# A change to a kernel

A Trainium2 kernel in raw Bass for eight cores. Each change is traced through the code before it is run; then its result is given, and at the end why.

## The inputs

The reference program's inputs, by name, type and shape, before any split over the cores:

~~~text
L0_attn_x: float32 [8, 512, 128]
L0_attn_W_DKV: float32 [128, 32]
L0_attn_W_UK: float32 [32, 128]
L0_attn_W_UV: float32 [32, 128]
L0_attn_W_UQ: float32 [128, 128]
L0_attn_W_O: float32 [128, 128]
L0_ffn_U1: float32 [128, 32]
L0_ffn_V1: float32 [32, 512]
L0_ffn_b1: float32 [512]
L0_ffn_U2: float32 [512, 32]
L0_ffn_V2: float32 [32, 128]
L0_ffn_b2: float32 [128]
L1_attn_W_A: float32 [128, 128]
L1_attn_W_B: float32 [128, 128]
L1_attn_W_C: float32 [128, 128]
L1_ffn_w_gate: int32 [384, 128]
L1_ffn_w_up: int32 [384, 128]
L1_ffn_w_down: int32 [128, 384]
~~~

## The kernel

This version passes the check below. Parts that the changes do not touch are left out, as marked.

~~~python
from contextlib import ExitStack
import numpy as np
import concourse.bass as bass
import concourse.mybir as mybir
F32 = mybir.dt.float32
BF16 = mybir.dt.bfloat16
I32 = mybir.dt.int32
ALU = mybir.AluOpType
ACT = mybir.ActivationFunctionType
AX_X = mybir.AxisListType.X
NCORES = 8
P = 128
SEQ = 512
BLK = SEQ // P
HEADS, HD = 16, 8
HH = HEADS // 2
HPQ = 4
QUADS = HEADS // HPQ
LAT = RANK = 32
FF = 512
FC = FF // P
HID = 384
HC = HID // P
SCALE = 1.0 / HD ** 0.5
PRODUCTS = ((0, 0), (0, 1), (1, 0), (1, 1), (0, 2), (2, 0))
PARTS = 3
MAX_ROW = 64
DIRECT = (0, 3)
MASKED = -1e30
EPS_LN = 1e-5
EPS_NORM = 1e-12
POWER_ITERS = 10
KRYLOV = POWER_ITERS + 2
NORMS = 2 * POWER_ITERS + 1
GAIN = 12.0
DEQUANT = 1.0 / 127.0
LEVELS = (7, 8, 9, 9)
POWERS = max(LEVELS) - 1
PAD = P // 2
LATE = 5
ONES_BF16_PAIR = float(np.array([0x3F803F80], np.uint32).view(np.float32)[0])
C_DKV, C_UKV, C_U1, C_V1, C_END = 0, P, 3 * P, 4 * P, 4 * P + FF
TILES = [(j, h, 1, P * (BLK - j)) for j in (0, 1) for h in range(4)]
TILES += [(2, 0, 2, 2 * P), (2, 2, 2, 2 * P), (3, 0, 4, P)]
NT = len(TILES)
NTILES = NT * QUADS
P_OFF = [0]
for _j in range(BLK):
    P_OFF.append(P_OFF[-1] + HPQ * P * (BLK - _j))
S1_ORDER = (10, 0, 1, 4, 5, 8, 2, 3, 6, 7, 9)
S2_ORDER = ((0, 1, 4, 5, 8, 2, 3, 6, 7, 9, 10),) + (QUADS - 1) * (tuple(range(NT)),)
S1_TILES_OF_PAIR = (6, 11)
NEGATIONS = ((0, 0), (0, 1), (1, 0), (2, 0), (3, 0), (3, 1))
WARM_START, WARM_FOLD, WARM_ROWS, WARM_ROWS_2 = 5, 1, 6, 2
MISC = [("spectral", 1), ("spectral", 2), ("spectral", 3), ("spectral", 4), ("spectral", 5), ("max_t", 0, 0),
        ("max_t", 0, 1), ("max_t", 1, 0), ("spectral", 6), ("max_t", 2, 0), ("ctx_t", 0), ("max_t", 3, 0),
        ("max_t", 3, 1), ("ctx_t", 1), ("spectral", 7), ("ctx_t", 2), ("power", 0), ("power", 1), ("power", 2),
        ("power", 3), ("power", 4), ("power", 5), ("power", 6), ("power", 7)]
def misc_filled(*what):
    return sum(use[0] != "power" for use in MISC[:MISC.index(what) + 1])
def misc_freed(*what):
    return sum(use[0] != "power" and not (use[0] == "max_t" and use[1] in DIRECT) for use in MISC[:MISC.index(what) + 1])
def last_max(n):
    return ("max_t", n, 1 if n in DIRECT else 0)
def s1_tile_of(k):
    n, p = divmod(k, NT)
    return (n,) + TILES[S1_ORDER[p]]
def s2_tile_of(k):
    n, p = divmod(k, NT)
    return (n,) + TILES[S2_ORDER[n][p]]
def exps_of_block(n, j):
    return NT * n + 1 + max(p for p, t in enumerate(S2_ORDER[n]) if TILES[t][0] == j)
def freed_before(k):
    return max(0, k - 2)
def build_program():
    nc = bass.Bass("TRN2", target_bir_lowering=False)
    def inp(name, shape, dt=F32):
        return nc.dram_tensor(name, shape, dt, kind="ExternalInput").ap()
    xT_in = inp("xT_in", [P, SEQ])
    wq_in = inp("wq_in", [P, P])
    w32_in = inp("w32_in", [LAT, C_END])
    wabc_in = inp("wabc_in", [P, 6, P])
    wo_in = inp("wo_in", [P, P])
    b1_in = inp("b1_in", [P, FC])
    u2_in = inp("u2_in", [P, FC, RANK])
    v2_in = inp("v2_in", [P, P])
    b2_in = inp("b2_in", [P, 1])
    wi_in = inp("wi_in", [P, 3 * HC, P], I32)
    out = nc.dram_tensor("out", [P, BLK, P], F32, kind="ExternalOutput").ap()
    with ExitStack() as ctx:
        def sb(name, shape, dt=F32):
            return ctx.enter_context(nc.sbuf_tensor(name, shape, dt))
        def sem(name):
            return ctx.enter_context(nc.semaphore(name))
        bank_s1 = ctx.enter_context(nc.psum_tensor("bank_s1", [P, 3, 512], F32))
        bank_s2 = ctx.enter_context(nc.psum_tensor("bank_s2", [P, 3, 512], F32))
        bank_ctx = ctx.enter_context(nc.psum_tensor("bank_ctx", [P, 512], F32))
        misc = ctx.enter_context(nc.psum_tensor("bank_misc", [P, 512], F32))
        misc_bf = misc[:, :].bitcast(BF16)
        ones = sb("ones", [P, P])
        ident = sb("ident", [P, P])
        ident_bf = sb("ident_bf", [P, P], BF16)
        causal = sb("causal", [P, P], BF16)
# ... lines 104 to 137 left out
        rfro = sb("rfro", [P, 3])
        rfro_p = sb("rfro_p", [3, 1])
        gain = sb("gain", [3, 1])
        root_gain = sb("root_gain", [3, 1])
        eps_scaled = sb("eps_scaled", [3, 1])
        m1 = sb("m1", [P, 3, P])
        m2 = sb("m2", [P, 3, P])
        m4 = sb("m4", [P, 3, P])
        us = sb("us", [P, 3, KRYLOV])
        moments_sb = sb("moments_sb", [P, 3, NORMS])
        nsq = sb("nsq", [3, NORMS])
        nrm = sb("nrm", [3, NORMS])
        scales = sb("scales", [3, NORMS])
        sig = sb("sig", [3, 4])
        dsig = sb("dsig", [3, 3])
        rsig = sb("rsig", [P, 3])
        wn = sb("wn", [P, 4, P])
        pw = sb("pw", [P, POWERS, 2, P])
        xn = sb("xn", [P, 4, BLK, P])
        x_t = sb("x_t", [P, 3, BLK, P])
        x_b = sb("x_b", [P, BLK, P])
        stats = sb("stats", [P, 4, BLK, 6])
        mv = sb("mv", [P, 4, BLK, 2])
        var_eps = sb("var_eps", [P, 4, BLK])
        rstd = sb("rstd", [P, 4, BLK])
        hid = sb("hid", [P, BLK, FC, P])
        low_rank = sb("low_rank", [P, BLK, P])
        h_sb = sb("h_sb", [P, max(LEVELS) + 1, PAD + SEQ])
        sil = sb("sil", [P, BLK, HC, P])
        hid2 = sb("hid2", [P, BLK, HC, P])
        scratch = sb("scratch", [P, 2])
        s_x = sem("x_transposed_loaded")
        s_wq = sem("query_weights_loaded")
        s_w32 = sem("low_rank_weights_loaded")
        s_w32b = sem("mlp_weights_loaded")
        s_wabc = sem("recurrence_weights_loaded")
        s_late = sem("late_inputs_loaded")
        s_const = sem("pool_constants_set")
        s_causalT = sem("transposed_mask_set")
        s_zero = sem("score_operands_preset")
        s_vset = sem("vector_constants_set")
        s_fold = sem("weights_folded")
        s_folded = sem("folds_copied")
        s_qkv = sem("queries_keys_values_done")
        s_hi = sem("high_parts_ready")
        s_mid = sem("middle_parts_ready")
        s_low = sem("low_parts_ready")
        s_rest = sem("rests_ready")
        s_v = sem("values_copied")
        s_rows = [sem(f"score_rows_of_half_{half}_placed") for half in range(2)]
        s_rows_pool = [sem(f"score_rows_of_half_{half}_placed_by_pool") for half in range(2)]
        s_pad = sem("state_padding_zeroed")
        s_wi = sem("integer_weights_loaded")
        s_wf = sem("integer_weights_scaled")
        s_sp = sem("spectral_steps_done")
        s_se = sem("spectral_steps_copied")
        s_sa = sem("spectral_squares_copied")
        s_warm = sem("warm_operand_set")
        s_dv = sem("spectral_vector_ops")
        s_mo = sem("spectral_products_ready")
        s_po = sem("spectral_pool_ops")
        s_sig = sem("inverse_sigmas_ready")
        s_wn = sem("matrices_normalised")
        s_pwd = sem("powers_done")
        s_pw = sem("powers_copied")
        s_mf = sem("misc_filled")
        s_mr = sem("misc_freed")
        s_s1 = sem("s1_tiles_done")
        s_max = sem("s1_tiles_reduced")
        s_nhi = sem("negated_max_high_ready")
        s_nm = sem("negated_max_ready")
        s_mdma = sem("max_rows_placed")
        s_mhead = [sem(f"max_rows_of_head_{h}_placed") for h in range(HPQ)]
        s_s2 = sem("s2_tiles_done")
        s_exp = sem("exp_tiles_done")
        s_msk = sem("prob_blocks_masked")
        s_pv = sem("pv_quads_done")
        s_cx = sem("contexts_copied")
        s_rs = sem("row_sums_inverted")
        s_lct = sem("last_context_halves_transposed")
        s_cn = sem("last_context_halves_normalised")
        s_ct = sem("context_halves_transposed_back")
        s_ctc = sem("context_halves_copied")
        s_y = [sem(f"branch_{k}_done") for k in range(4)]
        s_stats = [sem(f"norm_{k}_stats_ready") for k in range(4)]
        s_aggr = [sem(f"norm_{k}_moments_ready") for k in range(4)]
        s_eps = [sem(f"norm_{k}_variances_ready") for k in range(4)]
        s_root = [sem(f"norm_{k}_inverse_deviations_ready") for k in range(4)]
        s_norm = [sem(f"norm_{k}_done") for k in range(4)]
        s_tp = [sem(f"norm_{k}_transposed") for k in range(3)]
        s_tc = [sem(f"norm_{k}_transpose_copied") for k in range(3)]
        s_xb = sem("first_transposes_biased")
        s_h = sem("hidden_done")
        s_gelu = sem("gelu_done")
        s_lr = sem("low_rank_done")
        s_lrc = sem("low_rank_copied")
        s_in = sem("recurrence_inputs_done")
        s_level = [sem(f"tile_{q}_levels_done") for q in range(4)]
        s_state = [sem(f"tile_{q}_states_ready") for q in range(4)]
        s_gate = sem("gate_done")
        s_up = sem("up_done")
        s_sil = sem("silu_done")
        s_hid2 = sem("hidden2_ready")
        s_out = sem("output_written")
        def rows_of_product(t, half):
            a, b = PRODUCTS[t][0], PARTS + PRODUCTS[t][1]
            return (qk_all[t * HD:(t + 1) * HD, half * HH:(half + 1) * HH, :, :],
                    parts[half * HH * HD:(half + 1) * HH * HD, a:b + 1:b - a, :])
        def direct_rows(h):
            return misc_bf[32 * h:32 * h + 2, 0:SEQ]
        def score_tile(bank, k, heads, cols):
            return bank[:, k % 3, 0:heads * cols].rearrange("p (h c) -> p h c", h=heads)
        B = [bank_s1[:, n, :] for n in range(3)] + [bank_s2[:, n, :] for n in range(3)] + [bank_ctx[:, :], misc[:, :]]
        LAST_CTX, CTX_BACK = (B[0], B[5]), (B[0], B[5])
        BRANCH = ((B[1], B[2], B[3], B[4]),) + 3 * ((B[3], B[4], B[3], B[4]),)
        TRANSPOSED = (B[5], B[6])
        HIDDEN, LOW_RANK, POWER = (B[0], B[1]), B[2], B[7]
        STATE = (B[0], B[1], B[2], B[7])
        GATE, UP = (B[0], B[2]), (B[1], B[7])
        def state(level, q, back=0):
            first = PAD + q * P - back
            return h_sb[:, level, first:first + P]
        block = ctx.enter_context(nc.Block())
        @block.sync
        def _(sp):
            sp.dma_start(w32[:, 0:C_U1], w32_in[:, 0:C_U1]).then_inc(s_w32, 16)
            sp.dma_start(wq[:, :], wq_in).then_inc(s_wq, 16)
            sp.dma_start(w32[:, C_U1:C_END], w32_in[:, C_U1:C_END]).then_inc(s_w32b, 16)
            sp.wait_ge(s_zero, 2)
            for t, ready, count in ((0, s_hi, 2), (2, s_mid, 1), (1, s_mid, 2), (4, s_low, 2)):
                sp.wait_ge(ready, count)
                dst, src = rows_of_product(t, 0)
                sp.dma_start(dst, src).then_inc(s_rows[0], 16)
            for t in (0, 2, 1, 5, 4):
                dst, src = rows_of_product(t, 1)
                sp.dma_start(dst, src).then_inc(s_rows[1], 16)
            sp.dma_start(wi[:, :, :], wi_in).then_inc(s_wi, 16)
            sp.dma_start(wo[:, :], wo_in).then_inc(s_late, 16)
            sp.dma_start(u2[:, :, :], u2_in).then_inc(s_late, 16)
            sp.dma_start(v2[:, :], v2_in).then_inc(s_late, 16)
            sp.dma_start(b1[:, :], b1_in).then_inc(s_late, 16)
            sp.dma_start(b2[:, :], b2_in).then_inc(s_late, 16)
            for n in range(QUADS):
                if n not in DIRECT:
                    sp.wait_ge(s_mr, misc_freed("max_t", n, 0))
                    sp.dma_start(q_all[MAX_ROW:MAX_ROW + 2, HPQ * n:HPQ * n + HPQ, :], max_rows[:, :]).then_inc(s_mdma, 16)
            for i in range(BLK):
                sp.wait_ge(s_norm[3], i + 1)
                sp.dma_start(out[:, i, :], xn[:, 3, i, :]).then_inc(s_out, 16)
            sp.wait_ge(s_out, 16 * BLK)
        @block.gpsimd
        def _(pool):
            nc.gpsimd.memset(ones[:, :], 1.0).then_inc(s_const, 1)
            nc.gpsimd.memset(causal[:, :], 0.0).then_inc(s_const, 1)
            nc.gpsimd.memset(causalT[:, :], 0.0).then_inc(s_causalT, 1)
            nc.gpsimd.affine_select(out=ident[:, :], in_=ones[:, :], compare_op=ALU.is_equal, fill=0.0, base=0,
                                    pattern=[[1, P]], channel_multiplier=-1)._wait_ge(s_const, 2).then_inc(s_const, 1)
            nc.gpsimd.affine_select(out=causal[:, :], in_=causal[:, :], compare_op=ALU.is_ge, fill=MASKED, base=0,
                                    pattern=[[-1, P]], channel_multiplier=1).then_inc(s_const, 1)
            nc.gpsimd.memset(qk_f32[:, :, 1, :], ONES_BF16_PAIR).then_inc(s_zero, 1)
            nc.gpsimd.tensor_copy(ident_bf[:, :], ident[:, :])._wait_ge(s_const, 3).then_inc(s_const, 1)
            nc.gpsimd.memset(pick[:, :, :], 0.0).then_inc(s_const, 1)
            pool.wait_ge(s_const, 6)
            for i in range(3):
                nc.gpsimd.memset(pick[:, i, i:i + 1], 1.0).then_inc(s_const, 1)
            nc.gpsimd.memset(minus_half[:, :], -0.5).then_inc(s_const, 1)
            nc.gpsimd.memset(halves[:, :], 0.5).then_inc(s_const, 1)
            nc.gpsimd.affine_select(out=causalT[:, :], in_=causalT[:, :], compare_op=ALU.is_ge, fill=MASKED, base=0,
                                    pattern=[[1, P]], channel_multiplier=-1)._wait_ge(s_causalT, 1).then_inc(s_causalT, 1)
            pool.wait_ge(s_zero, 2)
            pool.wait_ge(s_mid, 2)
            for half in range(2):
                dst, src = rows_of_product(3, half)
                pool.dma_start(dst, src).then_inc(s_rows_pool[half], 16)
            nc.gpsimd.memset(h_sb[:, :, 0:PAD], 0.0).then_inc(s_pad, 1)
            pool.wait_ge(s_se, 2)
            nc.gpsimd.tensor_tensor(root_gain[:, :], gain[:, :], halves[:, 0:1], ALU.pow)._wait_ge(s_const, 11).then_inc(s_po, 1)
            nc.gpsimd.tensor_scalar(eps_scaled[:, :], root_gain[:, :], EPS_NORM, None, ALU.mult)._wait_ge(s_po, 1).then_inc(s_po, 1)
            def odd_products():
                nc.gpsimd.tensor_tensor(moments_sb[:, :, 0:NORMS:2], us[:, :, 0:KRYLOV - 1], us[:, :, 1:KRYLOV], ALU.mult)._wait_ge(s_mr, misc_freed("spectral", 5)).then_inc(s_mo, 1)
            def even_products():
                nc.gpsimd.tensor_tensor(moments_sb[:, :, 1:NORMS:2], us[:, :, 1:KRYLOV - 1], us[:, :, 1:KRYLOV - 1], ALU.mult)._wait_ge(s_mr, misc_freed("spectral", 5)).then_inc(s_mo, 1)
            def roots():
                nc.gpsimd.tensor_tensor(nrm[:, :], nsq[:, :], halves[:, :], ALU.pow)._wait_ge(s_mr, misc_freed("spectral", 6)).then_inc(s_po, 1)
            def scale(k):
                before = ones[0:3, 0:1] if k == 0 else scales[:, k - 1:k]
                nc.gpsimd.tensor_scalar(scales[:, k:k + 1], before, eps_scaled[:, :], nrm[:, k:k + 1],
                                        ALU.mult, ALU.add)._wait_ge(s_po, k + 3).then_inc(s_po, 1)
            def sigma(step):
                if step == 0:
                    nc.gpsimd.tensor_tensor(sig[:, 0:1], scales[:, NORMS - 2:NORMS - 1], scales[:, NORMS - 1:NORMS],
                                            ALU.mult)._wait_ge(s_po, NORMS + 3).then_inc(s_sig, 1)
                elif step == 1:
                    nc.gpsimd.tensor_scalar(sig[:, 2:3], sig[:, 0:1], sig[:, 1:2], root_gain[:, :], ALU.mult, ALU.mult)._wait_ge(s_sig, 2).then_inc(s_sig, 1)
                else:
                    nc.gpsimd.tensor_scalar(dsig[:, :], ident[0:3, 0:3], sig[:, 2:3], None, ALU.mult)._wait_ge(s_sig, 3).then_inc(s_sig, 1)
            def mask(n, j):
                blk = probs[:, n % 2, P_OFF[j]:P_OFF[j + 1]].rearrange("p (h c) -> p h c", h=HPQ)[:, :, 0:P]
                nc.gpsimd.affine_select(out=blk, in_=blk, compare_op=ALU.is_ge, fill=0.0, base=0,
                                        pattern=[[0, HPQ], [1, P]], channel_multiplier=-1)._wait_ge(s_exp, exps_of_block(n, j)).then_inc(s_msk, 1)
            def dequant(c):
                nc.gpsimd.tensor_scalar(wf[:, c, :], wi[:, c, :], DEQUANT, None, ALU.mult)._wait_ge(s_wi, 16).then_inc(s_wf, 1)
            def root(stage, i):
                nc.gpsimd.tensor_tensor(rstd[:, stage, i:i + 1], var_eps[:, stage, i:i + 1], minus_half[:, :],
                                        ALU.pow)._wait_ge(s_eps[stage], i + 1).then_inc(s_root[stage], 1)
            dequant(0); dequant(1); even_products(); odd_products(); dequant(2); dequant(3); dequant(4); dequant(5)
            dequant(6); dequant(7); dequant(8); mask(0, 0); mask(0, 1); mask(0, 2); mask(0, 3); roots(); scale(0)
            scale(1); mask(1, 0); scale(2); scale(3); mask(1, 1); scale(4); mask(1, 2); mask(1, 3); scale(5)
            scale(6); scale(7); scale(8); scale(9); mask(2, 0); scale(10); scale(11); scale(12); scale(13)
            scale(14); mask(2, 1); scale(15); mask(2, 2); scale(16); mask(2, 3); scale(17); scale(18); scale(19)
            scale(20); sigma(0); sigma(1); sigma(2); root(0, 0); root(0, 1); root(0, 2); root(0, 3); root(1, 0)
            root(1, 1); root(1, 2); root(1, 3); root(2, 0); root(2, 1); root(2, 2); root(2, 3); root(3, 0)
            root(3, 1); root(3, 2); root(3, 3)
        @block.scalar
        def _(act):
            act.dma_start(xT[:, :], xT_in).then_inc(s_x, 16)
            act.dma_start(wabc[:, :, :], wabc_in).then_inc(s_wabc, 16)
            def copy(dst, src):
                return nc.scalar.activation(dst, src, ACT.Copy)
            copy(wkv[:, :], bank_s2[:, 0, 0:2 * P])._wait_ge(s_fold, 1).then_inc(s_folded, 1)
            for which in range(2):
                copy(parts[:, PARTS * which, :], bank_s1[:, which, :])._wait_ge(s_qkv, which + 1).then_inc(s_hi, 1)
            for which in range(2):
                copy(parts[:, PARTS * which + 1, :], rest[:, which, :])._wait_ge(s_rest, which + 1).then_inc(s_mid, 1)
            act.wait_ge(s_zero, 2)
            act.wait_ge(s_low, 1)
            dst, src = rows_of_product(5, 0)
            act.dma_start(dst, src).then_inc(s_rows[0], 16)
            act.wait_ge(s_qkv, 3)
            copy(v_aug[:, :, :, 0:HD], bank_s1[:, 2, :].rearrange("p (k h d) -> p k h d", k=BLK, h=HEADS))._wait_ge(s_vset, 1).then_inc(s_v, 1)
            def small(first, width):
                return misc[:, first:first + 3 * width].rearrange("p (i k) -> p i k", i=3)
            def copy_spectral(i):
                act.wait_ge(s_mf, misc_filled("spectral", i))
                if i == 2:
                    copy(us[:, :, 1:2], small(0, 1)).then_inc(s_mr, 1)
                    copy(m2[:, :, :], bank_s2[:, 0, 0:3 * P].rearrange("p (i c) -> p i c", i=3))._wait_ge(s_sp, 1).then_inc(s_sa, 1)
                elif i == 3:
                    copy(us[:, :, 2:4], small(0, 2)).then_inc(s_mr, 1)
                elif i == 4 or i == 5:
                    copy(us[:, :, 4 * i - 12:4 * i - 8], small(0, 4)).then_inc(s_mr, 1)
                elif i == 6:
                    copy(nsq[:, :], misc[0:3, 0:NORMS]).then_inc(s_mr, 1)
                else:
                    copy(rsig[:, :], misc[:, 0:3]).then_inc(s_mr, 1)
            def scale_w(to):
                src, m = ((0, 0), (3, 0), (4, 1), (5, 2))[to]
                nc.scalar.activation(wn[:, to, :], wabc[:, src, :], ACT.Copy, scale=rsig[:, m:m + 1])._wait_ge(s_mr, misc_freed("spectral", 7)).then_inc(s_wn, 1)
            def copy_m4():
                copy(m4[:, :, :], bank_s2[:, 2, 0:3 * P].rearrange("p (i c) -> p i c", i=3))._wait_ge(s_sp, 2).then_inc(s_sa, 1)
            def copy_w1():
                copy(w1[:, :], bank_ctx[:, :])._wait_ge(s_fold, 2).then_inc(s_folded, 1)
            copy_spectral(2)
            def exp(k):
                n, j, h0, heads, cols = s2_tile_of(k)
                if k % NT == 0 and n >= 2:
                    act.wait_ge(s_pv, n - 1)
                dst = probs[:, n % 2, P_OFF[j] + h0 * cols:P_OFF[j] + (h0 + heads) * cols]
                nc.scalar.activation(dst.rearrange("p (h c) -> p h c", h=heads), score_tile(bank_s2, k, heads, cols), ACT.Exp,
                                     scale=SCALE)._wait_ge(s_s2, k + 1).then_inc(s_exp, 1)
            def copy_max(n, h):
                if n in DIRECT:
                    copy(q_all[MAX_ROW:MAX_ROW + 2, HPQ * n + h, :], direct_rows(h))._wait_ge(s_mf, misc_filled("max_t", n, h // 2)).then_inc(s_mhead[h], 1)
                else:
                    if n - 1 not in DIRECT:
                        act.wait_ge(s_mdma, 16)
                    copy(max_rows[:, :], misc_bf[0:2 * HPQ, 0:SEQ])._wait_ge(s_mf, misc_filled("max_t", n, 0)).then_inc(s_mr, 1)
            def copy_ctx(n):
                if n >= 1:
                    act.wait_ge(s_mf, misc_filled("ctx_t", n - 1))
                copy(ctx_sb[:, :], bank_ctx[:, :])._wait_ge(s_pv, n + 1).then_inc(s_cx, 1)
            def copy_last_ctx(half):
                first, end = half * 2 * P, (half + 1) * 2 * P
                act.wait_ge(s_mf, misc_filled("ctx_t", QUADS - 2))
                copy(ctx_sb[:, first:end], bank_ctx[:, first:end])._wait_ge(s_pv, QUADS).then_inc(s_cx, 1)
            def gelu_table():
                nc.scalar.activation(scratch[:, 0:1], ones[:, 0:1], ACT.Gelu_apprx_tanh)._wait_ge(s_const, 1)
            def copy_ctx_back(half):
                copy(ctxT[:, half * 2 * P:(half + 1) * 2 * P], CTX_BACK[half][:, 0:2 * P])._wait_ge(s_ct, half + 1).then_inc(s_ctc, 1)
            def copy_t(stage, i):
                copy(x_t[:, stage, i, :], TRANSPOSED[i % 2][:, 0:P])._wait_ge(s_tp[stage], i + 1).then_inc(s_tc[stage], 1)
            def copy_power(k):
                copy(pw[:, k, :, :], POWER[:, 0:2 * P].rearrange("p (i c) -> p i c", i=2))._wait_ge(s_pwd, k + 1).then_inc(s_pw, 1)
            def gelu(i):
                if i == 0:
                    act.wait_ge(s_late, 16 * LATE)
                for c in range(FC):
                    chunk = nc.scalar.activation(hid[:, i, c, :], HIDDEN[i % 2][:, c * P:(c + 1) * P], ACT.Gelu_apprx_tanh,
                                                 bias=b1[:, c:c + 1]).then_inc(s_gelu, 1)
                    if c == 0:
                        chunk._wait_ge(s_h, i + 1)
            def copy_low(i):
                copy(low_rank[:, i, :], LOW_RANK[:, 0:P])._wait_ge(s_lr, i + 1).then_inc(s_lrc, 1)
            def silu_table():
                nc.scalar.activation(scratch[:, 1:2], ones[:, 0:1], ACT.Silu)
            def copy_input(i):
                copy(state(0, i), STATE[i][:, 0:P])._wait_ge(s_in, i + 1).then_inc(s_state[i], 1)
            def silu(i):
                gate = GATE[i % 2][:, 0:HID].rearrange("p (c n) -> p c n", c=HC)
                nc.scalar.activation(sil[:, i, :, :], gate, ACT.Silu)._wait_ge(s_gate, i + 1).then_inc(s_sil, 1)
# ... lines 438 to 450 left out
        def _(dve):
# ... lines 452 to 458 left out
            for which in range(2):
                v.tensor_tensor(rest[:, which, :], bank_s1[:, which, :], parts[:, PARTS * which, :], ALU.subtract)._wait_ge(s_hi, which + 1).then_inc(s_rest, 1)
            v.reciprocal(rfro[:, :], misc[:, 0:3])._wait_ge(s_mf, misc_filled("spectral", 1)).then_inc(s_dv, 1)
            v.reciprocal(rfro_p[:, :], misc[0:3, 4:5]).then_inc(s_mr, 1)
# ... lines 463 to 468 left out
            def reduce(k):
                n, j, h0, heads, cols = s1_tile_of(k)
                v.tensor_reduce(row_max[:, n % 2, h0:h0 + heads, BLK - 1 - j], score_tile(bank_s1, k, heads, cols),
                                AX_X, ALU.max)._wait_ge(s_s1, k + 1).then_inc(s_max, 1)
            def heads_of(n, pair):
                return slice(2 * pair, 2 * pair + 2) if n in DIRECT else slice(0, HPQ)
            def negate(n, pair):
                hs = heads_of(n, pair)
                if n >= 2:
                    dve.wait_ge(s_mf, misc_filled(*last_max(n - 2)))
                v.tensor_scalar(neg_max[:, n % 2, 0, hs, :], row_max[:, n % 2, hs, :], -1.0, None, ALU.mult)._wait_ge(s_max, NT * n + S1_TILES_OF_PAIR[pair if n in DIRECT else 1]).then_inc(s_nhi, 1)
            def negate_low(n, pair):
                hs = heads_of(n, pair)
                v.scalar_tensor_tensor(out=neg_max[:, n % 2, 1, hs, :], in0=row_max[:, n % 2, hs, :], scalar=-1.0,
                                       in1=neg_max[:, n % 2, 0, hs, :], op0=ALU.mult, op1=ALU.subtract)._wait_ge(s_nhi, NEGATIONS.index((n, pair)) + 1).then_inc(s_nm, 1)
            def copy_max(n, h):
                v.tensor_copy(q_all[MAX_ROW:MAX_ROW + 2, HPQ * n + h, :], direct_rows(h))._wait_ge(s_mf, misc_filled("max_t", n, h // 2)).then_inc(s_mhead[h], 1)
            def sigma_recip():
                v.reciprocal(sig[:, 1:2], nsq[:, NORMS - 1:NORMS])._wait_ge(s_mr, misc_freed("spectral", 6)).then_inc(s_sig, 1)
            def ctx_recip(n):
                c = misc[:, :].rearrange("p (k h c) -> p k h c", k=BLK, h=HPQ)
                v.reciprocal(rsum[:, n % 2, :, :], c[:, :, :, HD])._wait_ge(s_mf, misc_filled("ctx_t", n)).then_inc(s_rs, 1)
            def ctx_norm(n):
                c = misc[:, :].rearrange("p (k h c) -> p k h c", k=BLK, h=HPQ)
                dst = ctx_n[:, :, n * HPQ * HD:(n + 1) * HPQ * HD].rearrange("p k (h d) -> p k h d", h=HPQ)
                v.tensor_tensor(dst, c[:, :, :, 0:HD], rsum[:, n % 2, :, :].unsqueeze(3).to_broadcast([P, BLK, HPQ, HD]),
                                ALU.mult)._wait_ge(s_rs, n + 1).then_inc(s_mr, 1)
            def last_ctx_recip(half):
                c = LAST_CTX[half][:, 0:2 * P].rearrange("p (k h c) -> p k h c", k=2, h=HPQ)
                v.reciprocal(rsum[:, (QUADS - 1) % 2, 2 * half:2 * half + 2, :], c[:, :, :, HD])._wait_ge(s_lct, half + 1).then_inc(s_rs, 1)
            def last_ctx_norm(half):
                n, two = QUADS - 1, slice(2 * half, 2 * half + 2)
                c = LAST_CTX[half][:, 0:2 * P].rearrange("p (k h c) -> p k h c", k=2, h=HPQ)
                dst = ctx_n[:, two, n * HPQ * HD:(n + 1) * HPQ * HD].rearrange("p k (h d) -> p k h d", h=HPQ)
                v.tensor_tensor(dst, c[:, :, :, 0:HD], rsum[:, n % 2, two, :].unsqueeze(3).to_broadcast([P, 2, HPQ, HD]),
                                ALU.mult)._wait_ge(s_rs, n + half + 1).then_inc(s_cn, 1)
            def moments(stage, i):
                v.bn_stats(stats[:, stage, i, :], BRANCH[stage][i][:, 0:P])._wait_ge(s_y[stage], i + 1).then_inc(s_stats[stage], 1)
            def aggr(stage, i):
                v.bn_aggr(mv[:, stage, i, :], stats[:, stage, i, :])._wait_ge(s_stats[stage], i + 1).then_inc(s_aggr[stage], 1)
            def eps(stage, i):
                v.tensor_scalar(var_eps[:, stage, i:i + 1], mv[:, stage, i, 1:2], EPS_LN, None, ALU.add)._wait_ge(s_aggr[stage], i + 1).then_inc(s_eps[stage], 1)
            def norm(stage, i):
                v.tensor_scalar(xn[:, stage, i, :], BRANCH[stage][i][:, 0:P], mv[:, stage, i, 0:1], rstd[:, stage, i:i + 1],
                                ALU.subtract, ALU.mult)._wait_ge(s_root[stage], i + 1).then_inc(s_norm[stage], 1)
            def copy_t(stage, i):
                v.tensor_copy(x_t[:, stage, i, :], TRANSPOSED[i % 2][:, 0:P])._wait_ge(s_tp[stage], i + 1).then_inc(s_tc[stage], 1)
            def copy_b(i):
                if i == 0:
                    dve.wait_ge(s_late, 16 * LATE)
                v.tensor_scalar(x_b[:, i, :], TRANSPOSED[i % 2][:, 0:P], b2[:, :], None, ALU.add)._wait_ge(s_tp[0], i + 1).then_inc(s_xb, 1)
            def copy_power(k):
                v.tensor_copy(pw[:, k, :, :], POWER[:, 0:2 * P].rearrange("p (i c) -> p i c", i=2))._wait_ge(s_pwd, k + 1).then_inc(s_pw, 1)
            def add(k, q):
                v.tensor_tensor(state(k + 1, q), STATE[q][:, 0:P], state(k, q), ALU.add)._wait_ge(s_level[q], k + 1).then_inc(s_state[q], 1)
            def product(i):
                up = UP[i % 2][:, 0:HID].rearrange("p (c n) -> p c n", c=HC)
                dve.wait_ge(s_sil, i + 1)
                v.tensor_tensor(hid2[:, i, :, :], up, sil[:, i, :, :], ALU.mult)._wait_ge(s_up, i + 1).then_inc(s_hid2, 1)
# ... lines 528 to 551 left out
        def _(pe):
            mm, tr = nc.tensor.matmul, nc.tensor.transpose
            def keep_warm(bank, n):
                for _ in range(n):
                    mm(bank, warm[:, :], warm[:, :].unsqueeze(1).to_broadcast([P, BLK, P]), start=True, stop=True)
            pe.wait_ge(s_warm, 1)
            keep_warm(misc[:, :], WARM_START)
            mm(bank_s2[:, 0, 0:2 * P], w32[:, C_DKV:C_DKV + P], w32[:, C_UKV:C_UKV + 2 * P], start=True, stop=True)._wait_ge(s_w32, 16).then_inc(s_fold, 1)
            keep_warm(misc[:, :], WARM_FOLD)
            pe.wait_ge(s_x, 16)
            mm(bank_s1[:, 0, :], wq[:, :], xT[:, :], start=True, stop=True)._wait_ge(s_wq, 16).then_inc(s_qkv, 1)
            mm(bank_s1[:, 1, :], wkv[:, 0:P], xT[:, :], start=True, stop=True)._wait_ge(s_folded, 1).then_inc(s_qkv, 1)
            pe.wait_ge(s_wabc, 16)
            for m in range(3):
# ... lines 566 to 569 left out
            for i in range(BLK):
                last = mm(bank_s1[:, 2, i * P:(i + 1) * P], xT[:, i * P:(i + 1) * P], wkv[:, P:2 * P], start=True, stop=True)
            last.then_inc(s_qkv, 1)
            pe.wait_ge(s_w32b, 16)
            mm(bank_ctx[:, :], w32[:, C_U1:C_U1 + P], w32[:, C_V1:C_V1 + FF], start=True, stop=True).then_inc(s_fold, 1)
            pe.wait_ge(s_rest, 1)
            keep_warm(bank_s1[:, 0, :], WARM_ROWS)
            def use_misc(*what):
                if MISC.index(what) > 0:
                    last = MISC[MISC.index(what) - 1]
                    if last[0] == "power":
                        pe.wait_ge(s_pw, last[1] + 1)
                    elif last[0] == "max_t" and last[1] in DIRECT:
                        for h in () if what == ("max_t", last[1], 1) else range(2 + 2 * last[2]):
                            pe.wait_ge(s_mhead[h], DIRECT.index(last[1]) + 1)
                    else:
                        pe.wait_ge(s_mr, misc_freed(*last))
            def spectral(i):
                use_misc("spectral", i)
                def next_powers(matrix, first, width):
                    for m in range(3):
                        last = mm(misc[:, m * width:(m + 1) * width], matrix[:, m, :], us[:, m, first:first + width],
                                  start=True, stop=True)
                    last.then_inc(s_mf, 1)
                if i == 2:
                    pe.wait_ge(s_se, 1)
                    pe.wait_ge(s_folded, 1)
                    pe.wait_ge(s_vset, 2)
                    next_powers(m1, 0, 1)
                    for m in range(3):
                        last = mm(bank_s2[:, 0, m * P:(m + 1) * P], m1[:, m, :], m1[:, m, :], start=True, stop=True)
                    last.then_inc(s_sp, 1)
                elif i == 3:
                    pe.wait_ge(s_sa, 1)
                    next_powers(m2, 0, 2)
                    for m in range(3):
                        last = mm(bank_s2[:, 2, m * P:(m + 1) * P], m2[:, m, :], m2[:, m, :], start=True, stop=True)
                    last.then_inc(s_sp, 1)
                elif i == 4 or i == 5:
                    pe.wait_ge(s_sa, 2)
                    next_powers(m4, 4 * i - 16, 4)
                elif i == 6:
                    pe.wait_ge(s_mo, 2)
                    pe.wait_ge(s_const, 9)
                    for m in range(3):
                        last = mm(misc[0:3, 0:NORMS], pick[:, m, :], moments_sb[:, m, :], start=(m == 0), stop=(m == 2))
                    last.then_inc(s_mf, 1)
                else:
                    mm(misc[:, 0:3], ones[0:3, :], dsig[:, :], start=True, stop=True)._wait_ge(s_sig, 4).then_inc(s_mf, 1)
            def s1(k):
                n, j, h0, heads, cols = s1_tile_of(k)
                if k == 0 or k == NTILES // 2:
                    half = k // (NTILES // 2)
                    pe.wait_ge(s_rows[half], 16 * (len(PRODUCTS) - 1))
                    pe.wait_ge(s_rows_pool[half], 16)
                if k == 0:
                    pe.wait_ge(s_const, 5)
                    pe.wait_ge(s_rest, 2)
                if k == 2:
                    pe.wait_ge(s_v, 1)
                i = BLK - 1 - j
                dst = score_tile(bank_s1, k, heads, cols)
                for h in range(heads):
                    hh = HPQ * n + h0 + h
                    scores = mm(dst[:, h, :], q_all[:, hh, i * P:(i + 1) * P], k_all[:, hh, 0:cols], start=True, stop=False)
                    if h == 0 and freed_before(k) > 0:
                        scores._wait_ge(s_max, freed_before(k))
                    last = mm(dst[:, h, cols - P:cols], ident_bf[:, :], causal[:, :], start=False, stop=True)
                last.then_inc(s_s1, 1)
            def s2(k):
                n, j, h0, heads, cols = s2_tile_of(k)
                if n in DIRECT and j == 0:
                    pe.wait_ge(s_mhead[h0], DIRECT.index(n) + 1)
                elif n not in DIRECT and k % NT == 0:
                    pe.wait_ge(s_mdma, 16 * n)
                if k == NTILES - NT:
                    pe.wait_ge(s_causalT, 2)
                if k == 0:
                    pe.wait_ge(s_sa, 2)
                dst = score_tile(bank_s2, k, heads, cols)
                for h in range(heads):
                    hh = HPQ * n + h0 + h
                    in_psum = n == QUADS - 1
                    last = mm(dst[:, h, :], k_all[:, hh, j * P:(j + 1) * P], q_all[:, hh, j * P:SEQ], start=True, stop=not in_psum)
                    if h == 0 and freed_before(k) > 0:
                        last._wait_ge(s_exp, freed_before(k))
                    if in_psum:
                        last = mm(dst[:, h, 0:P], ident_bf[:, :], causalT[:, :], start=False, stop=True)
                last.then_inc(s_s2, 1)
            def pv(n, j):
                if j == 0:
                    pe.wait_ge(s_v, 1)
                    pe.wait_ge(s_folded, 2)
                    if n >= 1:
                        pe.wait_ge(s_cx, n)
                p_j = probs[:, n % 2, P_OFF[j]:P_OFF[j + 1]].rearrange("p (h c) -> p h c", h=HPQ)
                for h in range(HPQ):
                    last = mm(bank_ctx[32 * h:32 * h + HD + 1, j * P:SEQ], v_aug[:, j, HPQ * n + h, :], p_j[:, h, :],
                              start=(j == 0), stop=(j == BLK - 1))
                    if h == 0 and n < QUADS - 1:
                        last._wait_ge(s_msk, BLK * n + j + 1)
                    elif h == 0:
                        last._wait_ge(s_exp, exps_of_block(n, j))
                if j == BLK - 1:
                    last.then_inc(s_pv, 1)
            spectral(2)
            keep_warm(bank_s1[:, 0, :], WARM_ROWS_2)
            def max_t(n, half):
                use_misc("max_t", n, half)
                rows = neg_max[:, n % 2, :, :, :]
                if n in DIRECT:
                    for h in (2 * half, 2 * half + 1):
                        for i in range(BLK):
                            last = tr(direct_rows(h)[:, i * P:(i + 1) * P], rows[:, :, h, i], ident_bf[:, :])
                            if h == 2 * half and i == 0:
                                last._wait_ge(s_nm, NEGATIONS.index((n, half)) + 1)
                else:
                    for i in range(BLK):
                        last = tr(misc_bf[0:2 * HPQ, i * P:(i + 1) * P], rows.rearrange("p a h b -> p (a h) b")[:, :, i], ident_bf[:, :])
                        if i == 0:
                            last._wait_ge(s_nm, NEGATIONS.index((n, 0)) + 1)
                last.then_inc(s_mf, 1)
            def ctx_t(n):
                use_misc("ctx_t", n)
                for i in range(BLK):
                    last = tr(misc[:, i * P:(i + 1) * P], ctx_sb[:, i * P:(i + 1) * P], ident[:, :])
                    if i == 0:
                        last._wait_ge(s_cx, n + 1)
                last.then_inc(s_mf, 1)
            def last_ctx_t(half):
                if half == 0:
                    pe.wait_ge(s_max, NTILES)
                else:
                    pe.wait_ge(s_exp, NTILES)
                for i in range(2):
                    first = (2 * half + i) * P
                    last = tr(LAST_CTX[half][:, i * P:(i + 1) * P], ctx_sb[:, first:first + P], ident[:, :])
                    if i == 0:
                        last._wait_ge(s_cx, QUADS + half)
                last.then_inc(s_lct, 1)
            def ctx_back(half):
                if half == 0:
                    pe.wait_ge(s_mr, misc_freed("ctx_t", QUADS - 2))
                for i in range(2):
                    last = tr(CTX_BACK[half][:, i * P:(i + 1) * P], ctx_n[:, 2 * half + i, :], ident[:, :])
                    if i == 0:
                        last._wait_ge(s_cn, half + 1)
                last.then_inc(s_ct, 1)
            def tile(x, i):
                return x[:, i * P:(i + 1) * P]
            def residual(stage, i):
                dst = BRANCH[stage][i][:, 0:P]
                if stage == 0:
                    if i < 2:
                        pe.wait_ge(s_max, NTILES)
                    else:
                        pe.wait_ge(s_exp, NTILES)
                elif i < 2:
                    pe.wait_ge(s_norm[stage - 1], i + 3)
                else:
                    pe.wait_ge(s_norm[stage], i - 1)
                if stage == 0:
                    mm(dst, tile(xT, i), ident[:, :], start=True, stop=False)
                elif stage == 1:
                    mm(dst, x_b[:, i, :], ident[:, :], start=True, stop=False)._wait_ge(s_xb, i + 1)
                else:
                    mm(dst, x_t[:, stage - 1, i, :], ident[:, :], start=True, stop=False)._wait_ge(s_tc[stage - 1], i + 1)
            def branch(stage, i):
# ... lines 738 to 744 left out
                elif stage == 2:
                    if i == 0:
                        pe.wait_ge(s_wn, 4)
                    last = mm(dst, state(LEVELS[i], i), wn[:, 3, :], start=False, stop=True)._wait_ge(s_state[i], LEVELS[i] + 1)
                else:
                    for c in range(HC):
                        last = mm(dst, hid2[:, i, c, :], wf[:, 2 * HC + c, :], start=False, stop=(c == HC - 1))
# ... lines 752 to 754 left out
            def transpose(stage, i):
# ... lines 756 to 763 left out
                elif i == 0:
                    pe.wait_ge(s_ctc, 2)
                else:
                    pe.wait_ge(s_cx, QUADS + 1)
                tr(TRANSPOSED[i % 2][:, 0:P], xn[:, stage, i, :], ident[:, :])._wait_ge(s_norm[stage], i + 1).then_inc(s_tp[stage], 1)
            def power(k):
                if k == 0:
                    use_misc("power", k)
                    m, mT = wn[:, 0, :], wn[:, 1, :]
                else:
                    if MISC[MISC.index(("power", k)) - 1][0] != "power":
                        use_misc("power", k)
                    m, mT = pw[:, k - 1, 0, :], pw[:, k - 1, 1, :]
                first = mm(POWER[:, 0:P], mT, m, start=True, stop=True)
                if k == 0:
                    first._wait_ge(s_wn, 2)
                else:
                    first._wait_ge(s_pw, k)
                mm(POWER[:, P:2 * P], m, mT, start=True, stop=True).then_inc(s_pwd, 1)
            def hidden(i):
                if i == 0:
                    pe.wait_ge(s_ctc, 1)
                elif i == 1:
                    pe.wait_ge(s_norm[0], 1)
                else:
                    pe.wait_ge(s_gelu, FC * (i - 1))
                for c in range(FC):
                    last = mm(HIDDEN[i % 2][:, c * P:(c + 1) * P], tile(w1, c), x_t[:, 0, i, :], start=True, stop=True)
                    if c == 0:
                        last._wait_ge(s_tc[0], i + 1)
                last.then_inc(s_h, 1)
            def low(i):
                if i == 0:
                    pe.wait_ge(s_norm[0], 2)
                else:
                    pe.wait_ge(s_lrc, i)
                for c in range(FC):
                    last = mm(LOW_RANK[c * RANK:(c + 1) * RANK, 0:P], u2[:, c, :], hid[:, i, c, :], start=True, stop=True)
                    last._wait_ge(s_gelu, FC * i + c + 1)
                last.then_inc(s_lr, 1)
            def input(i):
                if i == 0:
                    pe.wait_ge(s_wn, 3)
                if i < 2:
                    pe.wait_ge(s_gelu, FC * (i + 3))
                elif i == 2:
                    pe.wait_ge(s_lrc, BLK)
                else:
                    pe.wait_ge(s_pw, POWERS)
                mm(STATE[i][:, 0:P], wn[:, 2, :], x_t[:, 1, i, :], start=True, stop=True)._wait_ge(s_tc[1], i + 1).then_inc(s_in, 1)
            def level(k, q):
                d = 1 << k
                if k >= 1 and q == max(0, k - LEVELS[0] + 1):
                    pe.wait_ge(s_pw, k)
                if k == 0 and q == 0:
                    pe.wait_ge(s_pad, 1)
                before = q - max(1, d // P)
                at = k if before < 0 else min(k, LEVELS[before])
                if d >= P:
                    pe.wait_ge(s_state[before], at + 1)
                mT = wn[:, 1, :] if k == 0 else pw[:, k - 1, 1, :]
                mm(STATE[q][:, 0:P], mT, state(at, q, d), start=True, stop=True)._wait_ge(s_state[q], k + 1).then_inc(s_level[q], 1)
            def gate(i):
                if i == 0:
                    pe.wait_ge(s_wf, 3 * HC)
                if i < 2:
                    pe.wait_ge(s_state[2 * i], LEVELS[2 * i] + 1)
                else:
                    pe.wait_ge(s_sil, i - 1)
                for c in range(HC):
                    last = mm(GATE[i % 2][:, c * P:(c + 1) * P], wf[:, c, :], x_t[:, 2, i, :], start=True, stop=True)
                    if c == 0:
                        last._wait_ge(s_tc[2], i + 1)
                last.then_inc(s_gate, 1)
            def up(i):
                for c in range(HC):
                    last = mm(UP[i % 2][:, c * P:(c + 1) * P], wf[:, HC + c, :], x_t[:, 2, i, :], start=True, stop=True)
                    if c == 0 and i < 2:
                        last._wait_ge(s_state[2 * i + 1], LEVELS[2 * i + 1] + 1)
                    elif c == 0:
                        last._wait_ge(s_hid2, i - 1)
                last.then_inc(s_up, 1)
# ... lines 846 to 870 left out
_PROGRAM = {}
def kernel(L0_attn_x, L0_attn_W_DKV, L0_attn_W_UK, L0_attn_W_UV, L0_attn_W_UQ, L0_attn_W_O,
# ... lines 873 to 876 left out
    def by_dim(w):
        return np.asarray(w).reshape(-1, 2, HH, HD).transpose(0, 1, 3, 2).reshape(-1, P)
    A, B, C = (np.asarray(w) for w in (L1_attn_W_A, L1_attn_W_B, L1_attn_W_C))
    shared = {
# ... lines 881 to 888 left out
        "v2_in": np.ascontiguousarray(np.tile(np.asarray(L0_ffn_V2), (FC, 1))),
# ... lines 890 to 902 left out
~~~

## The check

Each version is built for the chip and then run in the instruction-level simulator with its race detector on. The run must end, and the outputs must be finite and agree with the reference within bounds. A version can fail by a data race, a semaphore race, a deadlock, NaN or inf, wrong values, a read of memory that it has not written, or a refusal by the build. The simulator fills memory that was never written with NaN and refuses most reads of bytes that still belong to an earlier tile.

## Change 1, to the kernel above

~~~diff
--- before.py
+++ after.py
@@ -51,7 +51,7 @@
 S2_ORDER = ((0, 1, 4, 5, 8, 2, 3, 6, 7, 9, 10),) + (QUADS - 1) * (tuple(range(NT)),)
 S1_TILES_OF_PAIR = (6, 11)
 NEGATIONS = ((0, 0), (0, 1), (1, 0), (2, 0), (3, 0), (3, 1))
-WARM_START, WARM_FOLD, WARM_ROWS, WARM_ROWS_2 = 5, 1, 6, 2
+WARM_START, WARM_FOLD, WARM_ROWS, WARM_ROWS_2, WARM_LANDED = 5, 3, 6, 8, 7
 MISC = [("spectral", 1), ("spectral", 2), ("spectral", 3), ("spectral", 4), ("spectral", 5), ("max_t", 0, 0),
         ("max_t", 0, 1), ("max_t", 1, 0), ("spectral", 6), ("max_t", 2, 0), ("ctx_t", 0), ("max_t", 3, 0),
         ("max_t", 3, 1), ("ctx_t", 1), ("spectral", 7), ("ctx_t", 2), ("power", 0), ("power", 1), ("power", 2),
@@ -674,6 +674,9 @@
                     last.then_inc(s_pv, 1)
             spectral(2)
             keep_warm(bank_s1[:, 0, :], WARM_ROWS_2)
+            for landed in range(1, len(PRODUCTS) - 1):
+                pe.wait_ge(s_rows[0], 16 * landed)
+                keep_warm(bank_s1[:, 0, :], WARM_LANDED)
             def max_t(n, half):
                 use_misc("max_t", n, half)
                 rows = neg_max[:, n % 2, :, :, :]
~~~

### Trace

1. Hunks, in order.
   - Constants: `WARM_FOLD` goes 1→3 and `WARM_ROWS_2` 2→8; `WARM_LANDED` = 7 is new. They count dummy matmuls into `misc` and `bank_s1[:, 0, :]`.
   - After `spectral(2)`: `for landed in range(1, len(PRODUCTS) - 1)` gives landed = 1, 2, 3, 4. Each trip waits `s_rows[0] >= 16 * landed` on the tensor queue, then issues 7 matmuls into `bank_s1[:, 0, :]`.

2. `WARM_FOLD`. `keep_warm(misc[:, :], WARM_FOLD)` runs after the fold matmul and before `pe.wait_ge(s_x, 16)`. The first readers of `misc` wait on `misc_filled("spectral", 1)`, whose fill comes later on the tensor queue, and matmuls complete in program order. Two more writes there change no ordering. The spectral(1) lines (566 to 569) are left out, but they sit after this point.

3. `WARM_ROWS_2` and the new bursts: can they overwrite queries that are still being read? The bank holds queries from `mm(bank_s1[:, 0, :], wq...)`. Its readers are the scalar copy to `parts` (first `s_hi`) and the vector subtract (first `s_rest`, which itself waits for `s_hi` 1). `pe.wait_ge(s_rest, 1)` stands before `keep_warm(bank_s1[:, 0, :], WARM_ROWS)`, so both reads are over. Bank 1 is not touched, nor is bank 2, which the values copy reads. Closed by that wait.

4. Operands. `warm` is ready behind `s_warm` 1. The output is 512 fp32 columns, one whole bank, and each matmul has start=True. S1 tile 0 then writes slot 0 with its own start=True from the same queue. No collision and no stale accumulation.

5. Deadlock? `s_rows[0]` receives sync DMAs for t = 0, 2, 1, 4 (four times 16) and a scalar DMA for t = 5 (16), 80 in all. The largest new wait is 64. The sources wait on `s_zero`, `s_hi`, `s_mid` and `s_low`. Their printed producers need `s_qkv`, `s_folded` and `s_rest`, all fed by tensor work before the new loop. `copy_spectral(2)` on scalar comes after its DMA and needs only the fill that `spectral(2)` has already issued. The lines producing `s_low` are partly left out; the printed lines show no cycle.

6. Which increments can meet each new wait? The sync queue runs:
   - t=0 after `s_hi` 2
   - t=2 after `s_mid` 1
   - t=1 after `s_mid` 2
   - t=4 after `s_low` 2

   No line waits for t=0's completion before t=2 starts. The scalar queue issues t=5 after `s_low` 1. All five add 16 to one semaphore.

7. landed=1, value 16. With t=0 and t=2 both in flight, 10 engine increments of t=0 plus 6 of t=2 also make 16. The Trainium skill's DMA page states this case: two DMAs in flight sharing a semaphore can pass an intermediate wait before either has landed, and completion is not FIFO per issuing engine.

8. landed=3, value 48. {0, 2, 1} reaches it; so does {0, 2, 5}, since t=5 is on the other queue behind only `s_low` 1 and t=1 may still be moving. landed=4, value 64: {0, 2, 1, 4} or {0, 2, 1, 5}. Nothing orders t=4 against t=5. Even if each DMA's 16 came as one step and one queue were in order, 64 would still be met by different increments.

9. Does the version before have this kind of wait? There, `s_rows[0]` is waited on only in `s1`, with `16 * (len(PRODUCTS) - 1)` = 80, the full total, which needs every increment. `s_late` is waited at 16*LATE and `s_out` at 16*BLK, also totals. `s_mdma` is waited at 16 for n=1 while two DMAs feed it, but the scalar queue's `act.wait_ge(s_mdma, 16)` before the second `max_rows` copy puts the second DMA behind the first. `s_rows_pool` is separate per half. So partial waits over unordered DMAs are new here.

10. Does it harm data? The matmuls behind the waits read only `warm`, and `s1(0)` still waits for 80 and for the pool's 16. Values stay right on every schedule. The waits themselves remain ambiguous, which a race detector on semaphores judges apart from data.

11. Weighing. Bank reuse, operands and progress close. The remaining fault is the series 16, 32, 48, 64 on `s_rows[0]`, met by increments of up to five unordered DMAs on two queues. It does not depend on the left-out lines. The forecast is a semaphore race, reported at the first of these waits; the doubt is whether a wait that guards no data is reported.

Verdict before the run: it fails with a semaphore race (chance of passing: 14 in 100).

### Result

The version failed with a semaphore race.

~~~text
SemaphoreRace: PE (I-576) waits for semaphore $118 score_rows_of_half_0_placed >= 16, which can be met by SP (I-51) (incremented it to 16) and also by SP (I-57) (incremented it to 80): on hardware the wait may pass after either.
~~~

## Trying a fix

Steps 6 to 8 found it: PE (I-576) is the landed=1 wait for 16, and SP (I-51) and SP (I-57) are unordered row DMAs on that one counter. Each awaited sync DMA needs its own semaphore; ordering the DMAs instead would serialise the placement.

~~~diff
--- before.py
+++ after.py
@@ -187,4 +187,5 @@
         s_rows = [sem(f"score_rows_of_half_{half}_placed") for half in range(2)]
         s_rows_pool = [sem(f"score_rows_of_half_{half}_placed_by_pool") for half in range(2)]
+        s_landed = {t: sem(f"score_rows_of_product_{t}_placed") for t in (0, 2, 1, 4)}
         s_pad = sem("state_padding_zeroed")
         s_wi = sem("integer_weights_loaded")
@@ -268,5 +269,5 @@
                 sp.wait_ge(ready, count)
                 dst, src = rows_of_product(t, 0)
-                sp.dma_start(dst, src).then_inc(s_rows[0], 16)
+                sp.dma_start(dst, src).then_inc(s_landed[t], 16)
             for t in (0, 2, 1, 5, 4):
                 dst, src = rows_of_product(t, 1)
@@ -621,5 +622,8 @@
                 if k == 0 or k == NTILES // 2:
                     half = k // (NTILES // 2)
-                    pe.wait_ge(s_rows[half], 16 * (len(PRODUCTS) - 1))
+                    pe.wait_ge(s_rows[half], 16 * (len(PRODUCTS) - 1 if half == 1 else 1))
+                    if half == 0:
+                        for t in (0, 2, 1, 4):
+                            pe.wait_ge(s_landed[t], 16)
                     pe.wait_ge(s_rows_pool[half], 16)
                 if k == 0:
@@ -675,6 +679,6 @@
             spectral(2)
             keep_warm(bank_s1[:, 0, :], WARM_ROWS_2)
-            for landed in range(1, len(PRODUCTS) - 1):
-                pe.wait_ge(s_rows[0], 16 * landed)
+            for t in (0, 2, 1, 4):
+                pe.wait_ge(s_landed[t], 16)
                 keep_warm(bank_s1[:, 0, :], WARM_LANDED)
             def max_t(n, half):
~~~

Each new semaphore receives one DMA's 16, so a wait for 16 has only one way to be met. `s_rows[0]` keeps only t=5, and `s1(0)` still requires all five DMAs and the pool's. Four more semaphores should fit in 256: `$118` plus the printed list ends well below it. The burst loop waits earlier than `s1` for t=4; a cycle through left-out lines is unlikely but remains the risk, as does an unseen use of `s_rows[0]`. Chance of passing: 91 in 100.

The patched version passed the check.

The run confirms that one semaphore per sync-queue DMA of the first half removes the ambiguity, that four more semaphores fit, and that the left-out lines the forecast guessed at form no cycle; the patched version was not run on a chip. This cures the fault. The four waits repeated in `s1` add no order, since the loop precedes it. Given up: a t=5 that lands early no longer releases a burst. `s_rows[1]` is awaited only at its total in the printed lines, so nothing printed needs the same repair.

## Why change 1 failed

The deciding rule is in the message and in the Trainium skill's DMA page: DMAs in flight that share a semaphore do not complete in a fixed order, so a partial count names no transfer. The kernel before the change was protected because its only printed wait on `s_rows[0]` was for the full total, which needs every increment.

On a chip the waits could pass early, but only warm-up matmuls on `warm` follow them, and `s1(0)` still waits for 80. Results would stay right, so only the checker objects (not run).

The trace in hindsight. The forecast before the run was right, and steps 6 to 8 decided it. Three details are false. Step 5's "needs only the fill" is false: the second copy in `copy_spectral(2)` also waits for `s_sp` 1, which `spectral(2)` has issued before the loop too, so the conclusion stands. Step 7's "10 engine increments of t=0 plus 6 of t=2" does not fit these transfers: the destination spans 8 partitions and the source 64, so by the skill's rule k is 8 and the issuing sequencer adds the other 8 at once; t=2 cannot contribute 6. 8 + 8 reaches 16 with no data landed (not run). Step 8's "behind only `s_low` 1" is false: `act.wait_ge(s_zero, 2)` also precedes that DMA. The result settles step 11's doubt: a wait guarding no data is reported. Step 5 rested partly on the left-out producer of `s_low`; the patched version ran to its end with a wait for the t=4 DMA, which needs `s_low` 2, at the same place.

To carry over. When a change adds intermediate waits on a semaphore that several unordered DMAs increment, check whether each threshold can be reached by a different set of them. A partial wait is safe only if each increment that it does not count is ordered after the wait or after the increments that it counts. For DMAs with no such order, wait for the full total or give each awaited DMA its own semaphore.
